# A change to a kernel

A Trainium2 kernel in raw Bass. Each change is traced through the code before it is run; then its result is given, and at the end why.

## The inputs

From the reference program:

~~~python
kernel_name = 'mk_adj_resnorm_d1_adj_128_269211'
_drawn_inputs = setup_inputs
def setup_inputs(seed: int = 0):
    np.random.seed(seed)
    _w = jnp.asarray
    def _rec_inputs():
        import jax
        import jax.numpy as jnp
        _gk = jax.random.key(seed)
        x = -9.806e-05 + 1 * jax.random.normal(jax.random.fold_in(_gk, 1), (8192, 128), jnp.float32)
        _a = jax.random.bernoulli(jax.random.fold_in(_gk, 2), 0.00390625, (8192, 8192))
        _a = jnp.logical_or(_a, jnp.eye(8192, dtype=bool))
        _af = _a.astype(jnp.float32)
        _af = _af * jax.random.uniform(jax.random.fold_in(_gk, 3), (8192, 8192), jnp.float32, 0.05, 1)
        adj = _af
        return x, adj
    x, adj = _rec_inputs()
    def _L0_gnn_setup():
        import jax, jax.numpy as jnp
        import numpy as np
        def _lap_mul(A, x):
            d = 1.0 / jnp.sqrt(jnp.sum(A, axis=-1))
            return d[:, None] * (A @ (d[:, None] * x))
        key = jax.random.key(seed)
        k1, k2, k3, k4, k5, k6 = jax.random.split(key, 6)
        N, D_IN, D_OUT = (4096, 128, 128)
        x = jax.random.normal(k1, (N, D_IN), dtype=jnp.float32)
        A = jax.random.uniform(k2, (N, N), dtype=jnp.float32)
        s1 = 1.0 / np.sqrt(D_IN)
        W1 = jax.random.uniform(k3, (D_IN, D_OUT), minval=-s1, maxval=s1, dtype=jnp.float32)
        b1 = jax.random.uniform(k4, (D_OUT,), minval=-s1, maxval=s1, dtype=jnp.float32)
        W2 = jax.random.uniform(k5, (D_IN, D_OUT), minval=-s1, maxval=s1, dtype=jnp.float32)
        b2 = jax.random.uniform(k6, (D_OUT,), minval=-s1, maxval=s1, dtype=jnp.float32)
        return {'x': x, 'A': A, 'W1': W1, 'b1': b1, 'W2': W2, 'b2': b2, 'sigma': 1, 'k': 4}
    _L0_gnn_all = _L0_gnn_setup()
    _L0_gnn_in = {k: v for k, v in _L0_gnn_all.items() if k in ('W1', 'b1', 'W2', 'b2', )}
    del _L0_gnn_all
    return {
        "x": x,
        "adj": adj,
        "L0_gnn_W1": _L0_gnn_in["W1"],
        "L0_gnn_b1": _L0_gnn_in["b1"],
        "L0_gnn_W2": _L0_gnn_in["W2"],
        "L0_gnn_b2": _L0_gnn_in["b2"],
    }
def setup_inputs(seed=0):
    import zlib
    import numpy as np
    out = dict(_drawn_inputs(seed))
    spreads = {}
    factors = {}
    for name, (base, spread) in spreads.items():
        noise = np.random.default_rng([zlib.crc32(name.encode()), seed]).standard_normal(out[name].shape)
        drawn = base * np.exp(spread * noise) if base else spread * noise
        out[name] = jnp.asarray(drawn.astype(out[name].dtype))
    for name, factor in factors.items():
        out[name] = (out[name] * factor).astype(out[name].dtype)
    return out
~~~

## The kernel

This version passes the check below. Parts that the changes do not touch are left out, as marked.

~~~python
import numpy as np
import concourse.bass as bass
from concourse import mybir
from contextlib import ExitStack
F32 = mybir.dt.float32
F32R = mybir.dt.float32r
U32 = mybir.dt.uint32
ALU = mybir.AluOpType
ACT = mybir.ActivationFunctionType
AX = mybir.AxisListType.X
N, D, P = 8192, 128, 128
T = N // P
BC = 512
B = N // BC
TB = BC // P
KNN, TOP = 4, 8
GT = 8
G = T // GT
HB = 9
HEAVY, LIGHT = 0, 1
EC = 2 * BC
NE = N // EC
SQH = B // 2
SLOTS_A, SLOTS_B = 6, 4
SLOT = TB * BC
PT = 2
PIECE = PT * BC
PIECES = GT // PT
RAW, SPLIT = 3, 2
LN_EPS, D2_EPS, SLOPE = 1e-5, 1e-10, 0.1
C_ID, C_WIN = 0, P
WIN = P + 2 * (SQH - 1)
C_E = C_WIN + WIN
C_MASK = C_E + SQH * P
C_ALL = C_MASK + 2
def constants():
    c = np.zeros((P, C_ALL), np.float32)
    c[:, C_ID:C_ID + P] = np.eye(P)
    c[:, C_WIN + 2 * (SQH - 1):C_WIN + 2 * SQH] = -0.5
    for k in range(SQH):
        c[2 * k:2 * k + 2, C_E + k * P:C_E + (k + 1) * P] = 1.0
    c[0::2, C_MASK] = 1.0
    c[1::2, C_MASK + 1] = 1.0
    return c
def plan_ab():
    one = []
    for b in range(B):
        low = list(range(0, b - b % 2, 2))
        high = list(range(b - b % 2 + 2, B, 2))
        order = []
        while low or high:
            more_high = len(high) * (len(order) + 1) > 0 and len(high) >= len(low)
            order.append((high if more_high else low).pop(0))
        order.append(b - b % 2)
        for q in order:
            one += [(b, q), (b, q + 1)]
    two = [(b, q) for b in reversed(range(B)) for q in range(b + 1, B)]
    return one, two
def build(nc, x, at, W1, b1, W2, b2, consts, out, xs_dram):
    one, two = plan_ab()
    n_one = len(one)
    ctx = ExitStack()
    with ctx:
        top_of = {"next": -(-nc.sbuf_base // 64) * 64}
        def sb(name, shape, dt=F32, at=None):
            if at is None:
                at = top_of["next"]
                top_of["next"] += -(-int(np.prod(shape[1:])) * 4 // 64) * 64
            top_of[name] = at
            return nc.alloc_sbuf_tensor_at(name, shape, dt, offset=at)
        def sem(name):
            return ctx.enter_context(nc.semaphore(name))
        R1 = sb("R1", [P, 2 * N])
        R2 = sb("R2", [P, N])
        ring = sb("ring", [P, SLOTS_B, TB, BC])
        zh = sb("zh", [P, N], F32R)
        zl = sb("zl", [P, N], F32R)
        sqn = sb("sqn", [P, 2, BC], F32R)
        sel = sb("sel", [P, SQH, P], F32R)
        zst = sb("zst", [P, 2, 2, P], F32R)
        ident = sb("ident", [P, P])
        w1 = sb("w1", [P, D])
        w2 = sb("w2", [P, D])
        b1r = sb("b1r", [P, D])
        b2r = sb("b2r", [P, D])
        masks = sb("masks", [P, 2])
        ones = sb("ones", [P, 1])
        rowsum = sb("rowsum", [P, T])
        dsc = sb("dsc", [P, T])
        sq = sb("sq", [P, T])
        d2s = sb("d2s", [P, T])
        sval_t = sb("sval_t", [P, T * KNN])
        tiny = sb("tiny", [P, 5, GT])
        xs = R1[:, 0:N].rearrange("p (t d) -> p t d", d=D)
        pairs = [ring[:, 0:2].rearrange("p s k c -> p (s k) c"), ring[:, 2:4].rearrange("p s k c -> p (s k) c"),
                 R1[:, N:N + 2 * SLOT].rearrange("p (k c) -> p k c", c=BC)]
        slots_a = [pairs[s // 2][:, s % 2 * TB:(s % 2 + 1) * TB] for s in range(SLOTS_A)]
        tmp = R1[:, 2 * N - SLOT:2 * N]
        part = [tmp[:, 0:BC], tmp[:, BC:2 * BC]]
        e_raw = tmp[:, 0:SQH * P]
        y = tmp[:, 0:BC]
        zn = tmp[:, BC:2 * BC].rearrange("p (j d) -> p j d", j=TB)
        window = tmp[:, 2 * BC:2 * BC + WIN]
        junk = tmp[:, 2 * BC + 256:2 * BC + 256 + P]
        z2 = tmp[:, 3 * BC:4 * BC]
        score = [R1[:, 0:N], R1[:, N:2 * N]]
        raw = [ring[:, :].rearrange("p s k c -> p (s k c)")[:, i * PIECE:(i + 1) * PIECE]
               .rearrange("p (k c) -> p k c", k=PT) for i in range(RAW)]
        over = top_of["ring"] + RAW * PIECE * 4
        ah = sb("ah", [P, SPLIT, PT, BC], F32R, at=over)
        al = sb("al", [P, SPLIT, PT, BC], F32R, at=over + SPLIT * PIECE * 4)
        xgh = sb("xgh", [P, GT, D], F32R, at=over + 2 * SPLIT * PIECE * 4)
        acc = R2[:, 0:HB * BC]
        at_ = [HB * BC]
        def cut(n):
            at_[0] += n
            return R2[:, at_[0] - n:at_[0]]
        xg = cut(GT * D).rearrange("p (j d) -> p j d", j=GT)
        flush = cut(BC)
# ... lines 120 to 125 left out
        assert at_[0] + GT * D <= N
        xgl = sb("xgl", [P, GT, D], F32R, at=top_of["R2"] + 4 * at_[0])
        xsc = R1[:, 0:N].rearrange("p (t d) -> p t d", d=D)
        bt = [N]
        def cut1(n):
            bt[0] += n
            return R1[:, bt[0] - n:bt[0]]
        gx = [cut1(TB * KNN * D).rearrange("p (j m d) -> p (j m) d", j=TB, m=KNN) for _ in range(2)]
        gs = [cut1(BC).rearrange("p (j d) -> p j d", j=TB) for _ in range(2)]
        yf = [cut1(BC) for _ in range(2)]
        xb = [cut1(BC).rearrange("p (j d) -> p j d", j=TB) for _ in range(2)]
        res = [cut1(BC).rearrange("p (j d) -> p j d", j=TB) for _ in range(2)]
        small = sb("small", [P, 2 * TB * (2 * KNN + 1 + 6 + 2 + 1)])
        ct = [0]
        def cut2(n):
            ct[0] += n
            return small[:, ct[0] - n:ct[0]]
        gidx = [cut2(TB * KNN).bitcast(U32) for _ in range(2)]
        gval = [cut2(TB * KNN) for _ in range(2)]
        gd2 = [cut2(TB) for _ in range(2)]
        stats = [cut2(TB * 6).rearrange("p (j s) -> p j s", j=TB) for _ in range(2)]
        mv = [cut2(TB * 2).rearrange("p (j s) -> p j s", j=TB) for _ in range(2)]
        rstd = [cut2(TB) for _ in range(2)]
        PS = ctx.enter_context(nc.psum_tensor("PS", [P, 8, BC], F32))
        gate = sem("gate")
        s_const = sem("s_const")
        s_x = sem("s_x")
        ld_a = [sem(f"ld_a{s}") for s in range(SLOTS_A)]
        const_ok = sem("const_ok")
        reduced = sem("reduced")
        summed = sem("summed")
        diag_done = sem("diag_done")
        sums_read = sem("sums_read")
        root_ok = sem("root_ok")
        xs_ok = sem("xs_ok")
        y_saved = sem("y_saved")
        prod2 = sem("prod2")
        y_ok = sem("y_ok")
        zraw = sem("zraw")
        zn_ok = sem("zn_ok")
        sq_ok = sem("sq_ok")
        zt = sem("zt")
        z2_ok = sem("z2_ok")
        zl_ok = sem("zl_ok")
# ... lines 170 to 192 left out
        s_xsc = sem("s_xsc")
        ld_c = [sem(f"ld_c{s}") for s in range(SLOTS_B)]
        prod4 = sem("prod4")
        rounded = sem("rounded")
# ... lines 197 to 199 left out
        def pair(name):
            return [sem(f"{name}_{k}") for k in ("heavy", "light")]
        dve4, fin = pair("dve4"), pair("fin")
        gi_ok = pair("gi_ok")
# ... lines 204 to 216 left out
            def __init__(self, eng, own, base):
                self.eng, self.own, self.base, self.n = eng, own, base, 0
            def __call__(self, ins):
                self.n += 1
                ins.then_inc(self.own, 1)
                self.eng.wait_ge(self.own, self.base + self.n)
        def hold(eng):
            eng.sem_inc(gate, 1)
        def bcast(ap, n):
            return ap.unsqueeze(len(ap.shape)).to_broadcast(list(ap.shape) + [n])
        def newton(link, r, root, y0, a, y1):
            link(nc.vector.reciprocal(y0, root))
            link(nc.vector.tensor_tensor(a, y0, y0, ALU.mult))
            link(nc.vector.tensor_tensor(a, a, r, ALU.mult))
            link(nc.vector.tensor_scalar(a, a, -0.5, 1.5, ALU.mult, ALU.add))
            link(nc.vector.tensor_tensor(y1, y0, a, ALU.mult))
        blocks2 = list(reversed(range(B)))
        last_quad = {}
        for n, (b, q) in enumerate(two):
            last_quad[b] = n + 1
        CHA, CHB = 2, 9
        TWO = HB - (B - HB)
        def is_first(n):
            return isinstance(n, int) and n == 0
        def lights(s):
            return [2 * s, 2 * s + 1] if isinstance(s, int) and s < TWO else [s + TWO]
        LATE, NP = 2, HB * PIECES
        early, late = (HB - LATE) * PIECES, LATE * PIECES
        turn = [[[] for _ in range(NE)] for _ in range(GT)]
        for k in range(late):
            at_k = (2 * k + 1) * NE // late
            turn[at_k // NE][at_k % NE].append((2, early + k))
        for k in range(early):
            at_k = 2 * NE + ((k + 1) * (GT - 2) * NE - 1) // early
            turn[at_k // NE][at_k % NE].append((1, k))
        @block.sync
        def _(sp):
            sp.dma_start(ident[:, :], consts[:, C_ID:C_ID + P]).then_inc(s_const, 16)
            sp.dma_start(e_raw, consts[:, C_E:C_E + SQH * P]).then_inc(s_const, 16)
            sp.dma_start(window, consts[:, C_WIN:C_WIN + WIN]).then_inc(s_const, 16)
            sp.dma_start(masks[:, :], consts[:, C_MASK:C_MASK + 2]).then_inc(s_const, 16)
            sp.dma_start(w1[:, :], W1).then_inc(s_const, 16)
            sp.dma_start(w2[:, :], W2).then_inc(s_const, 16)
            sp.dma_start(b1r[:, :], b1.partition_broadcast(P)).then_inc(s_const, 16)
            sp.dma_start(b2r[:, :], b2.partition_broadcast(P)).then_inc(s_const, 16)
            for n, (b, q) in enumerate(one + two):
                m = n - SLOTS_A
                if m >= n_one:
                    sp.wait_ge(prod2, m - n_one + 1)
                elif m >= 0:
                    sp.wait_ge(summed, m // 2 + 1)
                    if m % B >= B - 2:
                        sp.wait_ge(diag_done, m // B + 1)
                sp.dma_start(slots_a[n % SLOTS_A], at[b, q])\
                  .then_inc(ld_a[n % SLOTS_A], 16)
                if n == 1:
                    sp.dma_start(xs, x.rearrange("(t p) d -> p t d", p=P)).then_inc(s_x, 16)
            sp.wait_ge(prod2, len(two))
            sp.wait_ge(y_ok, B)
            sp.dma_start(xg, x[0:GT * P].rearrange("(t p) d -> p t d", p=P)).then_inc(s_xn, 16)
            def group_loads(g, first):
                for k in range(NP):
                    ib, p = k // PIECES, k % PIECES
                    if not first or k >= RAW:
                        sp.wait_ge(rest, g * NP + (k - RAW + 1))
                    half = p % (TB // PT) * PT
                    src = at[ib, bass.ds(g * (GT // TB) + p // (TB // PT), 1), :, half:half + PT, :]
                    sp.dma_start(raw[k % RAW], src.rearrange("o p k c -> p (o k) c")).then_inc(ld_b[k % RAW], 16)
                    if k == RAW - 1:
                        sp.wait_ge(xg_ok, g + 1)
                        dst = xs_dram[bass.ds(g * GT * P, GT * P)]
                        sp.dma_start(dst.rearrange("(t p) d -> p t d", p=P), xg).then_inc(s_xg, 16)
                        if not (isinstance(g, int) and g == G - 1):
                            sp.wait_ge(s_xg, 16 * (g + 1))
                            src = x[bass.ds((g + 1) * GT * P, GT * P)]
                            sp.dma_start(xg, src.rearrange("(t p) d -> p t d", p=P)).then_inc(s_xn, 16)
            group_loads(0, True)
            with sp.Fori(1, G - 1) as g:
                group_loads(g, False)
            group_loads(G - 1, False)
            sp.wait_ge(s_xg, 16 * G)
            sp.wait_ge(placed, T)
            sp.dma_start(xsc, xs_dram.rearrange("(t p) d -> p t d", p=P)).then_inc(s_xsc, 16)
            sp.wait_ge(prodb, G * NP)
            def step_loads(s, first):
                for h in range(B):
                    slot = h % SLOTS_B
                    if not first or h >= SLOTS_B:
                        sp.wait_ge(prod4, s * B + (h - SLOTS_B + 1))
                    src = at[bass.ds(HB + s, 1), h]
                    sp.dma_start(ring[:, slot], src.rearrange("o p k c -> p (o k) c")).then_inc(ld_c[slot], 16)
            step_loads(0, True)
            with sp.Fori(1, B - HB) as s:
                step_loads(s, False)
        @block.tensor
        def _(pe):
            pe.wait_ge(const_ok, 1)
            started = [0] * B
            for m in range(n_one // 2):
                b = one[2 * m][0]
                prod, sums = PS[:, b % 2], PS[:, 2 + b % 2]
                first_pair, last_pair = 2 * m % B == 0, 2 * m % B == B - 2
                def products(n, q):
                    pe.wait_ge(ld_a[n % SLOTS_A], 16 * (n // SLOTS_A + 1))
                    pe.wait_ge(xs_ok, q + 1)
                    start = started[b] == 0
                    started[b] += 1
                    if start and b >= 2:
                        pe.wait_ge(y_saved, b - 1)
                    for k in range(TB):
                        i = pe.matmul(prod, xs[:, q * TB + k], slots_a[n % SLOTS_A][:, k], start=start and k == 0,
                                      stop=q == b and k == TB - 1)
                    return i
                for n in (2 * m, 2 * m + 1):
                    if one[n][1] < b:
                        products(n, one[n][1])
                pe.wait_ge(reduced, m + 1)
                if first_pair and b >= 2:
                    pe.wait_ge(sums_read, b - 1)
                for j in range(TB):
                    i = pe.matmul(sums[:, j:j + 1], part[m % 2][:, j * P:(j + 1) * P], ones[:, :],
                                  start=first_pair and j == 0, stop=last_pair and j == TB - 1,
                                  skip_group_check=True)
                i.then_inc(summed, 1)
                if last_pair:
                    n = 2 * m + (one[2 * m][1] != b)
                    products(n, b).then_inc(diag_done, 1)
            def z_raw(pi):
                b = blocks2[pi]
                pe.wait_ge(y_ok, pi + 1)
                if pi >= 1:
                    pe.wait_ge(zn_ok, pi)
                for j in range(TB):
                    i = pe.matmul(PS[:, 4, j * P:(j + 1) * P], y[:, j * P:(j + 1) * P], w1[:, :],
                                  start=True, stop=True)
                i.then_inc(zraw, 1)
            def z_transposed(pi):
                pe.wait_ge(zn_ok, pi + 1)
                if pi >= 1:
                    pe.wait_ge(zl_ok, pi)
                    pe.wait_ge(z2_ok, pi)
                for j in range(TB):
                    i = pe.transpose(PS[:, 5, j * P:(j + 1) * P], zn[:, j], ident[:, :])
                i.then_inc(zt, 1)
            def squares(pi):
                b = blocks2[pi]
                k = b % SQH
                pe.wait_ge(z2_ok, pi + 1)
                pe.matmul(PS[:, 6 + b // SQH], window[:, 2 * (SQH - 1 - k):2 * (SQH - 1 - k) + P], z2,
                          start=k == SQH - 1, stop=k == 0).then_inc(sqs, 1)
            n = n_one
            for pi, b in enumerate(blocks2):
                prod = PS[:, pi % 2]
                if pi >= 1:
                    if pi >= 3:
                        pe.wait_ge(y_ok, pi - 1)
                    else:
                        pe.wait_ge(y_saved, B)
                for q in range(b + 1, B):
                    pe.wait_ge(ld_a[n % SLOTS_A], 16 * (n // SLOTS_A + 1))
                    for k in range(TB):
                        i = pe.matmul(prod, xs[:, q * TB + k], slots_a[n % SLOTS_A][:, k],
                                      start=q == b + 1 and k == 0, stop=q == B - 1 and k == TB - 1)
                    i.then_inc(prod2, 1)
                    n += 1
                if pi >= 1:
                    z_raw(pi - 1)
                if pi >= 2:
                    z_transposed(pi - 2)
                if pi >= 3:
                    squares(pi - 3)
            z_raw(B - 1)
            z_transposed(B - 2)
            squares(B - 3)
            z_transposed(B - 1)
            squares(B - 2)
            squares(B - 1)
            def scores(g, j, c, first):
                par = j % 2
                if c == 0:
                    pe.wait_ge(st_ok, 2 * (GT * g + j) + 2)
                if not (first and j == 0 and c < 2):
                    pe.wait_ge(copied, NE * (GT * g + j) + c - 1)
                for h in range(2):
                    cc = 2 * c + h
                    bank = PS[:, 2 * (c % 2) + h]
                    cols = slice(cc * BC, (cc + 1) * BC)
                    pe.matmul(bank, zst[:, par, 0], zh[:, cols], start=True, stop=False)
                    pe.matmul(bank, zst[:, par, 0], zl[:, cols], start=False, stop=False)
                    pe.matmul(bank, zst[:, par, 1], zh[:, cols], start=False, stop=False)
                    i = pe.matmul(bank, sel[:, cc % SQH], sqn[:, cc // SQH], start=False, stop=True)
                i.then_inc(gram, 1)
            def piece(g, k):
                ib, p, s = k // PIECES, k % PIECES, k % SPLIT
                bank = PS[:, 4 + ib % 3]
                if p == 0:
                    if not (isinstance(g, int) and g == 0 and ib < 3):
# ... lines 414 to 426 left out
            def group_pe(g):
                for j in range(GT):
                    for c in range(NE):
                        scores(g, j, c, isinstance(g, int) and g == 0)
                        for back, k in turn[j][c]:
                            if not isinstance(g, int) or g >= back:
                                piece(g - back, k)
# ... lines 434 to 444 left out
            def quads(s, hs):
                for h in hs:
                    slot = h % SLOTS_B
                    pe.wait_ge(ld_c[slot], 16 * ((B // SLOTS_B) * s + h // SLOTS_B + 1))
                    if h == 0 and not is_first(s):
                        pe.wait_ge(yf_ok[HEAVY], s)
                    for kk in range(TB):
                        i = pe.matmul(PS[:, HEAVY], xsc[:, h * TB + kk], ring[:, slot, kk],
                                      start=h == 0 and kk == 0, stop=h == B - 1 and kk == TB - 1)
                    i.then_inc(prod4, 1)
            def gathered(k, n):
                if k == LIGHT and not is_first(n):
                    pe.wait_ge(yf_ok[k], n)
                pe.wait_ge(gs_ok[k], n + 1)
                for j in range(TB):
                    i = pe.matmul(PS[:, k, j * P:(j + 1) * P], gs[k][:, j], ident[:, :],
                                  start=k == LIGHT, stop=True, skip_group_check=True)
                i.then_inc(u_ok[k], 1)
            def times_w2(k, n):
                pe.wait_ge(yf_ok[k], n + 1)
                if not is_first(n):
                    pe.wait_ge(var_ok[k], n)
                for j in range(TB):
                    i = pe.matmul(PS[:, 2 + k, j * P:(j + 1) * P], yf[k][:, j * P:(j + 1) * P], w2[:, :],
                                  start=True, stop=True)
                i.then_inc(v_ok[k], 1)
            def step_pe(s):
# ... lines 472 to 479 left out
                quads(s, [7, 8, 9, 10, 11])
                if len(ls) > 1:
                    gathered(LIGHT, ls[1])
                    quads(s, [12, 13])
                    times_w2(LIGHT, ls[1])
                    quads(s, [14, 15])
                else:
                    quads(s, [12, 13, 14, 15])
                gathered(HEAVY, s)
            for s in range(TWO):
                step_pe(s)
            with pe.Fori(TWO, B - HB) as s:
                step_pe(s)
            times_w2(HEAVY, B - HB - 1)
        @block.scalar
        def _(act):
            for b in range(B):
                act.wait_ge(sums_read, b + 1)
                act.activation(tiny[:, 0, 0:TB], rowsum[:, b * TB:(b + 1) * TB], ACT.Sqrt).then_inc(root_ok, 1)
                act.wait_ge(diag_done, b + 1)
                act.activation(R2[:, b * BC:(b + 1) * BC], PS[:, b % 2], ACT.Copy).then_inc(y_saved, 1)
                if b < B - 1:
                    act.wait_ge(xs_ok, b + 1)
            def z_squares(pi):
                b = blocks2[pi]
                act.wait_ge(zn_ok, pi + 1)
                for j in range(TB):
                    if pi + j:
                        act.wait_ge(sq_ok, TB * pi + j)
                    act.activation(junk, zn[:, j], ACT.Square,
                                   accum_out=sq[:, b * TB + j:b * TB + j + 1]).then_inc(sq_ok, 1)
            def z_split(pi):
                b = blocks2[pi]
                act.wait_ge(zt, pi + 1)
                act.activation(zh[:, b * BC:(b + 1) * BC], PS[:, 5], ACT.Copy)
                if pi >= 1:
                    act.wait_ge(sqs, pi)
                act.activation(z2, PS[:, 5], ACT.Square).then_inc(z2_ok, 1)
            for pi in range(B):
                z_squares(pi)
                z_split(pi)
            def s_of_distances(g):
                act.wait_ge(dist_ok, g + 1)
                act.activation(dist, dist, ACT.Sqrt).then_inc(act3, 1)
                act.wait_ge(act3, g + 1)
                act.activation(near, dist, ACT.Exp, scale=-0.5).then_inc(near_ok, 1)
            def root_of_sums(g):
                act.wait_ge(r2_ok, g + 1)
                act.activation(tiny[:, 1], tiny[:, 0], ACT.Sqrt).then_inc(root2_ok, 1)
            def round_piece(g, k):
                turns = (NP // RAW) * g + k // RAW + 1
                n, k = NP * g + k, k % NP
                act.wait_ge(ld_b[k % RAW], 16 * turns)
                if not (isinstance(g, int) and n < SPLIT):
                    act.wait_ge(prodb, n - SPLIT + 1)
                act.activation(ah[:, k % SPLIT], raw[k % RAW], ACT.Copy).then_inc(rounded, 1)
            def flush_unit(g, ib):
                act.wait_ge(prodb, PIECES * (HB * g + ib + 1))
                if not (isinstance(g, int) and g == 0 and ib == 0):
                    act.wait_ge(added, HB * g + ib)
                act.activation(flush, PS[:, 4 + ib % 3], ACT.Copy).then_inc(flushed, 1)
            def group_act(g):
                first = isinstance(g, int) and g == 0
                for j in range(GT):
                    for c in range(NE):
                        if c == 0 and not (first and j < 2):
                            act.wait_ge(placed, GT * g + j - 1)
                        if c == 0 and first and j == 0:
                            act.wait_ge(prod2, len(two))
                            act.wait_ge(sqs, B)
                        act.wait_ge(gram, NE * (GT * g + j) + c + 1)
                        act.activation(score[j % 2][:, c * EC:(c + 1) * EC],
                                       PS[:, 2 * (c % 2):2 * (c % 2) + 2].rearrange("p b c -> p (b c)"),
                                       ACT.Copy).then_inc(copied, 1)
                        if not first and (j, c) == (1, 1):
                            s_of_distances(g - 1)
# ... lines 556 to 580 left out
            def block_io(k, n, row):
# ... lines 582 to 584 left out
                if k == HEAVY:
                    act.wait_ge(u_ok[k], n + 1)
                    if not is_first(n):
                        act.wait_ge(v_ok[k], n)
                    act.activation(yf[k], PS[:, k], ACT.Copy).then_inc(yf_ok[k], 1)
                act.wait_ge(var_ok[k], n + 1)
                act.activation(rstd[k], mv[k][:, :, 1], ACT.Sqrt).then_inc(std_ok[k], 1)
# ... lines 592 to 594 left out
            def step_act(s):
                for l in lights(s):
                    block_io(LIGHT, l, l * BC)
                block_io(HEAVY, s, (HB + s) * BC)
# ... lines 599 to 605 left out
        def _(pool):
            def stationary(g, j, first):
                if not (first and j < 2):
                    pool.wait_ge(gram, NE * (GT * g + j - 1))
                    hold(pool)
                t = (GT * g + j) * P
                pool.tensor_copy(zst[:, j % 2, 0], zh[:, bass.ds(t, P)]).then_inc(st_ok, 1)
                pool.tensor_copy(zst[:, j % 2, 1], zl[:, bass.ds(t, P)]).then_inc(st_ok, 1)
            def add_unit(g, ib):
                pool.wait_ge(flushed, HB * g + ib + 1)
                cols = acc[:, ib * BC:(ib + 1) * BC]
                pool.tensor_tensor(cols, cols, flush, ALU.add).then_inc(added, 1)
            def rest_of_piece(g, k):
                n, k = NP * g + k, k % NP
                pool.wait_ge(rounded, n + 1)
                pool.tensor_tensor(al[:, k % SPLIT], raw[k % RAW], ah[:, k % SPLIT].bitcast(F32), ALU.subtract)\
                    .then_inc(rest, 1)
# ... lines 623 to 650 left out
            for k in range(NP):
                if k + 1 < NP:
                    rest_of_piece(G - 1, k + 1)
                if k % PIECES == 0:
                    add_unit(*((G - 1, k // PIECES - 1) if k else (G - 2, HB - 1)))
            add_unit(G - 1, HB - 1)
            pool.wait_ge(s_xg, 16 * G)
            def gather(k, n):
                pool.wait_ge(gi_ok[k], n + 1)
                hold(pool)
                for i in range(TB * KNN):
                    pool.indirect_dma_start(
                        gx[k][:, i], None, xs_dram,
                        bass.IndirectOffsetOnAxis(ap=gidx[k][:, i:i + 1], axis=0)).then_inc(s_gx[k], 16)
            gather(LIGHT, 0)
            gather(HEAVY, 0)
            def step_gathers(s):
                for l in lights(s):
                    if not (isinstance(l, int) and l == HB - 1):
                        gather(LIGHT, l + 1)
                if not (isinstance(s, int) and s == B - HB - 1):
                    gather(HEAVY, s + 1)
            for s in range(TWO):
                step_gathers(s)
            with pool.Fori(TWO, B - HB - 1) as s:
                step_gathers(s)
        @block.vector
        def _(v):
            link = Link(v, dve, 0)
            v.memset(ones[:, :], 1.0).then_inc(dve, 1)
            link.n += 1
            v.wait_ge(s_const, 16 * 8)
            link(v.tensor_copy(sel[:, :, :].rearrange("p k m -> p (k m)"), e_raw))
            v.sem_inc(const_ok, 1)
            v.wait_ge(s_x, 16)
            for m in range(n_one // 2):
                b = one[2 * m][0]
                if m >= 2:
                    v.wait_ge(summed, m - 1)
                for n in (2 * m, 2 * m + 1):
                    v.wait_ge(ld_a[n % SLOTS_A], 16 * (n // SLOTS_A + 1))
                v.tensor_reduce(part[m % 2], pairs[m % 3].rearrange("p k c -> p c k"), AX, ALU.add)\
                 .then_inc(reduced, 1)
                if 2 * m % B != B - 2:
                    continue
                v.wait_ge(summed, m + 1)
                cols = slice(b * TB, (b + 1) * TB)
                v.tensor_copy(rowsum[:, cols], PS[:, 2 + b % 2, 0:TB]).then_inc(sums_read, 1)
                v.wait_ge(sums_read, b + 1)
                v.wait_ge(root_ok, b + 1)
                newton(link, rowsum[:, cols], tiny[:, 0, 0:TB], tiny[:, 1, 0:TB], tiny[:, 2, 0:TB], dsc[:, cols])
                v.tensor_tensor(xs[:, cols], xs[:, cols], bcast(dsc[:, cols], D), ALU.mult).then_inc(xs_ok, 1)
            def make_y(pi):
                b = blocks2[pi]
                v.wait_ge(y_saved, B if b == B - 1 else B)
                if pi == 0:
                    v.wait_ge(summed, n_one // 2)
                else:
                    v.wait_ge(zraw, pi)
                cols = R2[:, b * BC:(b + 1) * BC]
                if b == B - 1:
                    v.tensor_copy(y, cols).then_inc(y_ok, 1)
                else:
                    v.wait_ge(prod2, last_quad[b])
                    v.tensor_tensor(y, cols, PS[:, pi % 2], ALU.add).then_inc(y_ok, 1)
            def make_z(pi):
                b = blocks2[pi]
                v.wait_ge(zraw, pi + 1)
                if pi >= 1:
                    v.wait_ge(zt, pi)
                    v.wait_ge(sq_ok, TB * pi)
                for j in range(TB):
                    t = b * TB + j
                    i = v.scalar_tensor_tensor(zn[:, j], PS[:, 4, j * P:(j + 1) * P], dsc[:, t:t + 1], b1r[:, :],
                                               ALU.mult, ALU.add)
                link(i)
                v.scalar_tensor_tensor(zn, zn, SLOPE, zn, ALU.mult, ALU.max).then_inc(zn_ok, 1)
            def make_zl(pi):
                b = blocks2[pi]
                cols = slice(b * BC, (b + 1) * BC)
                v.wait_ge(z2_ok, pi + 1)
                v.tensor_tensor(zl[:, cols], PS[:, 5], zh[:, cols].bitcast(F32), ALU.subtract).then_inc(zl_ok, 1)
            for pi in range(B):
                make_y(pi)
# ... lines 735 to 741 left out
            for h in range(2):
                hi = tmp[:, h * BC:(h + 1) * BC]
                link(v.tensor_copy(sqn[:, h], PS[:, 6 + h]))
                link(v.tensor_tensor(hi, PS[:, 6 + h], sqn[:, h].bitcast(F32), ALU.subtract))
                link(v.tensor_scalar(hi, hi, masks[:, 1:2], None, ALU.mult))
                link(v.scalar_tensor_tensor(sqn[:, h], sqn[:, h].bitcast(F32), masks[:, 0:1], hi, ALU.mult, ALU.add))
            v.sem_inc(sqn_ok, 1)
            K3 = GT + CHA + CHB
            def base3(g):
                return K3 * g - (0 if is_first(g) else CHA + CHB)
            def find(g, j):
                before = 0 if is_first(g) else CHA if j == 0 else CHA + CHB
                v.wait_ge(copied, NE * (GT * g + j + 1))
                hold(v)
                v.max(top[:, j], score[j % 2]).then_inc(dve3, 1)
                v.wait_ge(dve3, base3(g) + before + j + 1)
                hold(v)
                v.max_index(place[:, j], top[:, j], score[j % 2]).then_inc(placed, 1)
            def chain_a(g):
                lk = Link(v, dve3, base3(g + 1))
                v.wait_ge(placed, GT * (g + 1))
                lk(v.tensor_scalar(dist, top[:, :, 0:KNN], -2.0, None, ALU.mult))
                lk(v.tensor_tensor(dist, dist, bcast(sq[:, bass.ds(g * GT, GT)], KNN), ALU.add))
                assert lk.n == CHA
                v.tensor_scalar(dist, dist, 0.0, D2_EPS, ALU.max, ALU.add).then_inc(dist_ok, 1)
                hold(v)
                v.tensor_copy(sidx[:, bass.ds(g * GT, GT)], place[:, :, 0:KNN]).then_inc(idx_ok, 1)
                v.wait_ge(idx_ok, g + 1)
                hold(v)
            def chain_b(g, behind):
# ... lines 772 to 774 left out
                lk(v.tensor_reduce(tiny[:, 2], near, AX, ALU.add))
                v.tensor_tensor(tiny[:, 0], tiny[:, 2], rowsum[:, tiles], ALU.add).then_inc(r2_ok, 1)
                v.wait_ge(r2_ok, g + 1)
                hold(v)
# ... lines 779 to 791 left out
            def group_dve(g):
                if not is_first(g):
                    chain_a(g - 1)
                find(g, 0)
                if not is_first(g):
                    chain_b(g - 1, 1)
                for j in range(1, GT):
                    find(g, j)
# ... lines 800 to 804 left out
            LKF, LKD = 2, 7
            v.wait_ge(added, HB * G)
            def fetch(k, n):
                lk = Link(v, dve4[k], LKF * n)
                tiles = bass.ds(((HB + n) if k == HEAVY else n) * TB, TB)
                if not is_first(n):
                    v.wait_ge(gs_ok[k], n)
                hold(v)
                lk(v.tensor_copy(gidx[k], sidx[:, tiles].rearrange("p t m -> p (t m)")))
                hold(v)
                lk(v.tensor_copy(gval[k], sval[:, tiles].rearrange("p t m -> p (t m)")))
                assert lk.n == LKF
                v.sem_inc(gi_ok[k], 1)
            def weigh(k, n):
                v.wait_ge(s_gx[k], 16 * TB * KNN * (n + 1))
                i = v.tensor_tensor(gx[k], gx[k], bcast(gval[k], D), ALU.mult)
                i.then_inc(wt_ok[k], 1)
                v.wait_ge(wt_ok[k], n + 1)
                if not is_first(n):
                    v.wait_ge(u_ok[k], n)
                v.tensor_reduce(gs[k], gx[k].rearrange("p (j m) d -> p j d m", m=KNN), AX, ALU.add)\
                 .then_inc(gs_ok[k], 1)
            def finish(k, n):
                lk = Link(v, fin[k], LKD * n)
                ib = (HB + n) if k == HEAVY else n
                if k == LIGHT:
                    v.wait_ge(u_ok[k], n + 1)
                    if not is_first(n):
                        v.wait_ge(v_ok[k], n)
                    v.tensor_tensor(yf[k], PS[:, k], acc[:, bass.ds(n * BC, BC)], ALU.add).then_inc(yf_ok[k], 1)
                hold(v)
                lk(v.tensor_copy(gd2[k], d2s[:, bass.ds(ib * TB, TB)]))
# ... lines 837 to 850 left out
                lk(i)
                v.tensor_scalar(mv[k][:, :, 1], mv[k][:, :, 1], LN_EPS, None, ALU.add).then_inc(var_ok[k], 1)
                v.wait_ge(std_ok[k], n + 1)
                lk(v.reciprocal(rstd[k], rstd[k]))
# ... lines 855 to 864 left out
            def step_dve(s):
                for l in lights(s):
                    weigh(LIGHT, l)
                    if not (isinstance(l, int) and l == HB - 1):
                        fetch(LIGHT, l + 1)
                    finish(LIGHT, l)
                weigh(HEAVY, s)
                if not (isinstance(s, int) and s == B - HB - 1):
                    fetch(HEAVY, s + 1)
                finish(HEAVY, s)
# ... lines 875 to 879 left out
def kernel(x, adj, L0_gnn_W1, L0_gnn_b1, L0_gnn_W2, L0_gnn_b2):
# ... lines 881 to 883 left out
    at = np.ascontiguousarray(adj.reshape(B, BC, T // TB, TB, P).transpose(0, 2, 4, 3, 1))
# ... lines 885 to 891 left out
    ins = {k: nc.dram_tensor(k, a.shape, F32, kind="ExternalInput").ap() for k, a in arrays.items()}
    out = nc.dram_tensor("out", (N, D), F32, kind="ExternalOutput").ap()
    xs_dram = nc.dram_tensor("xs_dram", (N, D), F32, kind="Internal").ap()
# ... lines 895 to 898 left out
~~~

## The check

Each version is built for the chip and then run in the instruction-level simulator with its race detector on. The run must end, and the outputs must be finite and agree with the reference within bounds. A version can fail by a data race, a semaphore race, a deadlock, NaN or inf, wrong values, a read of memory that it has not written, or a refusal by the build. The simulator fills memory that was never written with NaN and refuses most reads of bytes that still belong to an earlier tile. The race detector takes semaphore waits and drains, with what follows from them, as order. Queue order serves between TensorE's matmuls and transposes, except in the row-tile case below; on another engine it does not order a compute instruction's write after an earlier compute instruction's read, whatever the distance. It also counts as data races, when nothing orders them, two engines on one PSUM bank and 32-partition quadrant, reads included; two matmuls from different row tiles of one tiling mode into one bank and quadrant; and two Pool instructions in which different Q7 cores both read or both write the same 16 partitions, the cores being counted from each operand's start partition. A wait on an engine's compute instruction covers its earlier compute instructions. Most reads of SBUF or PSUM bytes last written under another tensor's name are refused, padding included.

## Change 1, to the kernel above

~~~diff
--- before.py
+++ after.py
@@ -21,7 +21,11 @@
 EC = 2 * BC
 NE = N // EC
 SQH = B // 2
-SLOTS_A, SLOTS_B = 6, 4
+SLOTS_A, SLOTS_B = 14, 4
+SLOTS_2 = 6
+YB = 7
+DEFER = (0, 1, 2, 2, 3, 3, 3, 2, 2, 1, 0, 0, 0, 0, 0, 0)
+AHEAD = 3
 SLOT = TB * BC
 PT = 2
 PIECE = PT * BC
@@ -42,23 +46,52 @@
     c[0::2, C_MASK] = 1.0
     c[1::2, C_MASK + 1] = 1.0
     return c
+def held(b):
+    return range(b - DEFER[b], b)
 def plan_ab():
-    one = []
+    loads, products, closed = [], [], {}
     for b in range(B):
-        low = list(range(0, b - b % 2, 2))
-        high = list(range(b - b % 2 + 2, B, 2))
+        keep = [q for q in range(b + 1, B) if b in held(q)]
+        low = list(range(b))
+        high = [q for q in range(b + 1, B) if q not in keep]
         order = []
         while low or high:
             more_high = len(high) * (len(order) + 1) > 0 and len(high) >= len(low)
             order.append((high if more_high else low).pop(0))
-        order.append(b - b % 2)
-        for q in order:
-            one += [(b, q), (b, q + 1)]
-    two = [(b, q) for b in reversed(range(B)) for q in range(b + 1, B)]
-    return one, two
+        order += keep[::-1] + [b]
+        loads.append(order)
+    for b in range(B):
+        on_arrival = [q for q in loads[b] if q < b]
+        ahead = sum(q < b - 1 for q in loads[b][:AHEAD + 1])
+        late = [] if b == 0 else [(b - 1, b - 1)] + [(r, b - 1) for r in reversed(held(b - 1))]
+        products.append([(b, q) for q in on_arrival[:ahead]] + late + [(b, q) for q in on_arrival[ahead:]])
+    products.append([(B - 1, B - 1)] + [(r, B - 1) for r in held(B - 1)])
+    two = [(b, q) for b in reversed(range(B)) for q in range(b + 1, B) if b not in held(q)]
+    return loads, products, two
 def build(nc, x, at, W1, b1, W2, b2, consts, out, xs_dram):
-    one, two = plan_ab()
+    loads, products, two = plan_ab()
+    one = [(b, q) for b in range(B) for q in loads[b]]
     n_one = len(one)
+    load_at = {bq: n for n, bq in enumerate(one)}
+    flat = [bq for part_ in products for bq in part_]
+    prod_at = {bq: n + 1 for n, bq in enumerate(flat)}
+    closed = {b: max(prod_at[bq] for bq in flat if bq[0] == b) for b in range(B)}
+    def left(n):
+        b, q = one[n]
+        if (b, q) not in prod_at:
+            return n + 2
+        return n + 3 if q < b else B * (q + 1) + AHEAD + 4
+    slot_of, turn_of, before_of, now = [], [], [], [None] * SLOTS_A
+    uses = [0] * SLOTS_A
+    for n in range(n_one + len(two)):
+        may = range(SLOTS_A) if n < n_one else range(SLOTS_2)
+        key = [(-1 if now[k] is None else left(now[k]) if now[k] < n_one else now[k] + 3, k) for k in may]
+        k = min(key)[1]
+        slot_of.append(k)
+        before_of.append(now[k])
+        uses[k] += 1
+        turn_of.append(16 * uses[k])
+        now[k] = n
     ctx = ExitStack()
     with ctx:
         top_of = {"next": -(-nc.sbuf_base // 64) * 64}
@@ -92,11 +125,14 @@
         sval_t = sb("sval_t", [P, T * KNN])
         tiny = sb("tiny", [P, 5, GT])
         xs = R1[:, 0:N].rearrange("p (t d) -> p t d", d=D)
-        pairs = [ring[:, 0:2].rearrange("p s k c -> p (s k) c"), ring[:, 2:4].rearrange("p s k c -> p (s k) c"),
-                 R1[:, N:N + 2 * SLOT].rearrange("p (k c) -> p k c", c=BC)]
-        slots_a = [pairs[s // 2][:, s % 2 * TB:(s % 2 + 1) * TB] for s in range(SLOTS_A)]
+        cache = sb("cache", [P, SLOTS_A - SLOTS_2, TB, BC], at=top_of["zh"])
+        slots_a = [ring[:, k] for k in range(SLOTS_B)]
+        slots_a += [R1[:, N + k * SLOT:N + (k + 1) * SLOT].rearrange("p (k c) -> p k c", c=BC) for k in range(2)]
+        slots_a += [cache[:, k] for k in range(SLOTS_A - SLOTS_2)]
+        total = R1[:, N + 2 * SLOT:N + 3 * SLOT]
         tmp = R1[:, 2 * N - SLOT:2 * N]
-        part = [tmp[:, 0:BC], tmp[:, BC:2 * BC]]
+        half = tmp[:, 0:2 * BC]
+        part = tmp[:, 3 * BC:4 * BC]
         e_raw = tmp[:, 0:SQH * P]
         y = tmp[:, 0:BC]
         zn = tmp[:, BC:2 * BC].rearrange("p (j d) -> p j d", j=TB)
@@ -152,9 +188,10 @@
         s_x = sem("s_x")
         ld_a = [sem(f"ld_a{s}") for s in range(SLOTS_A)]
         const_ok = sem("const_ok")
-        reduced = sem("reduced")
+        rows_added = sem("rows_added")
+        part_ok = sem("part_ok")
         summed = sem("summed")
-        diag_done = sem("diag_done")
+        prod1 = sem("prod1")
         sums_read = sem("sums_read")
         root_ok = sem("root_ok")
         xs_ok = sem("xs_ok")
@@ -260,15 +297,14 @@
             sp.dma_start(b1r[:, :], b1.partition_broadcast(P)).then_inc(s_const, 16)
             sp.dma_start(b2r[:, :], b2.partition_broadcast(P)).then_inc(s_const, 16)
             for n, (b, q) in enumerate(one + two):
-                m = n - SLOTS_A
-                if m >= n_one:
+                m = before_of[n]
+                if m is not None and m >= n_one:
                     sp.wait_ge(prod2, m - n_one + 1)
-                elif m >= 0:
-                    sp.wait_ge(summed, m // 2 + 1)
-                    if m % B >= B - 2:
-                        sp.wait_ge(diag_done, m // B + 1)
-                sp.dma_start(slots_a[n % SLOTS_A], at[b, q])\
-                  .then_inc(ld_a[n % SLOTS_A], 16)
+                elif m is not None:
+                    sp.wait_ge(rows_added, (B - 1) * (m // B) + max(m % B, 1))
+                    if one[m] in prod_at:
+                        sp.wait_ge(prod1, prod_at[one[m]])
+                sp.dma_start(slots_a[slot_of[n]], at[b, q]).then_inc(ld_a[slot_of[n]], 16)
                 if n == 1:
                     sp.dma_start(xs, x.rearrange("(t p) d -> p t d", p=P)).then_inc(s_x, 16)
             sp.wait_ge(prod2, len(two))
@@ -312,35 +348,29 @@
         def _(pe):
             pe.wait_ge(const_ok, 1)
             started = [0] * B
-            for m in range(n_one // 2):
-                b = one[2 * m][0]
-                prod, sums = PS[:, b % 2], PS[:, 2 + b % 2]
-                first_pair, last_pair = 2 * m % B == 0, 2 * m % B == B - 2
-                def products(n, q):
-                    pe.wait_ge(ld_a[n % SLOTS_A], 16 * (n // SLOTS_A + 1))
-                    pe.wait_ge(xs_ok, q + 1)
-                    start = started[b] == 0
-                    started[b] += 1
-                    if start and b >= 2:
-                        pe.wait_ge(y_saved, b - 1)
-                    for k in range(TB):
-                        i = pe.matmul(prod, xs[:, q * TB + k], slots_a[n % SLOTS_A][:, k], start=start and k == 0,
-                                      stop=q == b and k == TB - 1)
-                    return i
-                for n in (2 * m, 2 * m + 1):
-                    if one[n][1] < b:
-                        products(n, one[n][1])
-                pe.wait_ge(reduced, m + 1)
-                if first_pair and b >= 2:
-                    pe.wait_ge(sums_read, b - 1)
-                for j in range(TB):
-                    i = pe.matmul(sums[:, j:j + 1], part[m % 2][:, j * P:(j + 1) * P], ones[:, :],
-                                  start=first_pair and j == 0, stop=last_pair and j == TB - 1,
-                                  skip_group_check=True)
+            def product(b, q):
+                n = load_at[b, q]
+                first = started[b] == 0
+                started[b] += 1
+                pe.wait_ge(ld_a[slot_of[n]], turn_of[n])
+                pe.wait_ge(xs_ok, q + 1)
+                if first and b >= YB:
+                    pe.wait_ge(y_saved, b - YB + 1)
+                for k in range(TB):
+                    i = pe.matmul(PS[:, b % YB], xs[:, q * TB + k], slots_a[slot_of[n]][:, k],
+                                  start=first and k == 0, stop=prod_at[b, q] == closed[b] and k == TB - 1)
+                i.then_inc(prod1, 1)
+            for b in range(B):
+                for r, q in products[b]:
+                    product(r, q)
+                pe.wait_ge(part_ok, b + 1)
+                if b >= 1:
+                    pe.wait_ge(sums_read, b)
+                for j in range(TB):
+                    i = pe.matmul(PS[:, YB, j:j + 1], part[:, j * P:(j + 1) * P], ones[:, :], start=True, stop=True)
                 i.then_inc(summed, 1)
-                if last_pair:
-                    n = 2 * m + (one[2 * m][1] != b)
-                    products(n, b).then_inc(diag_done, 1)
+            for r, q in products[B]:
+                product(r, q)
             def z_raw(pi):
                 b = blocks2[pi]
                 pe.wait_ge(y_ok, pi + 1)
@@ -372,11 +402,12 @@
                         pe.wait_ge(y_ok, pi - 1)
                     else:
                         pe.wait_ge(y_saved, B)
-                for q in range(b + 1, B):
-                    pe.wait_ge(ld_a[n % SLOTS_A], 16 * (n // SLOTS_A + 1))
+                qs = [q for r, q in two if r == b]
+                for q in qs:
+                    pe.wait_ge(ld_a[slot_of[n]], turn_of[n])
                     for k in range(TB):
-                        i = pe.matmul(prod, xs[:, q * TB + k], slots_a[n % SLOTS_A][:, k],
-                                      start=q == b + 1 and k == 0, stop=q == B - 1 and k == TB - 1)
+                        i = pe.matmul(prod, xs[:, q * TB + k], slots_a[slot_of[n]][:, k],
+                                      start=q == qs[0] and k == 0, stop=q == qs[-1] and k == TB - 1)
                     i.then_inc(prod2, 1)
                     n += 1
                 if pi >= 1:
@@ -493,11 +524,15 @@
             times_w2(HEAVY, B - HB - 1)
         @block.scalar
         def _(act):
+            saved = 0
             for b in range(B):
                 act.wait_ge(sums_read, b + 1)
                 act.activation(tiny[:, 0, 0:TB], rowsum[:, b * TB:(b + 1) * TB], ACT.Sqrt).then_inc(root_ok, 1)
-                act.wait_ge(diag_done, b + 1)
-                act.activation(R2[:, b * BC:(b + 1) * BC], PS[:, b % 2], ACT.Copy).then_inc(y_saved, 1)
+                while saved < B and all(q <= b for r, q in flat if r == saved):
+                    act.wait_ge(prod1, closed[saved])
+                    act.activation(R2[:, saved * BC:(saved + 1) * BC], PS[:, saved % YB], ACT.Copy)\
+                       .then_inc(y_saved, 1)
+                    saved += 1
                 if b < B - 1:
                     act.wait_ge(xs_ok, b + 1)
             def z_squares(pi):
@@ -683,29 +718,43 @@
             link(v.tensor_copy(sel[:, :, :].rearrange("p k m -> p (k m)"), e_raw))
             v.sem_inc(const_ok, 1)
             v.wait_ge(s_x, 16)
-            for m in range(n_one // 2):
-                b = one[2 * m][0]
-                if m >= 2:
-                    v.wait_ge(summed, m - 1)
-                for n in (2 * m, 2 * m + 1):
-                    v.wait_ge(ld_a[n % SLOTS_A], 16 * (n // SLOTS_A + 1))
-                v.tensor_reduce(part[m % 2], pairs[m % 3].rearrange("p k c -> p c k"), AX, ALU.add)\
-                 .then_inc(reduced, 1)
-                if 2 * m % B != B - 2:
-                    continue
-                v.wait_ge(summed, m + 1)
+            def add_quad(b, i):
+                n = B * b + i
+                if i == 1:
+                    v.wait_ge(ld_a[slot_of[n - 1]], turn_of[n - 1])
+                else:
+                    v.wait_ge(rows_added, (B - 1) * b + i - 1)
+                v.wait_ge(ld_a[slot_of[n]], turn_of[n])
+                other = slots_a[slot_of[n - 1]] if i == 1 else total.rearrange("p (k c) -> p k c", c=BC)
+                v.tensor_tensor(total.rearrange("p (k c) -> p k c", c=BC), other, slots_a[slot_of[n]], ALU.add)\
+                 .then_inc(rows_added, 1)
+            def add_tiles(b):
+                v.wait_ge(rows_added, (B - 1) * (b + 1))
+                link(v.tensor_tensor(half, total[:, 0:2 * BC], total[:, 2 * BC:4 * BC], ALU.add))
+                v.tensor_tensor(part, half[:, 0:BC], half[:, BC:2 * BC], ALU.add).then_inc(part_ok, 1)
+            def read_sums(b):
+                v.wait_ge(summed, b + 1)
+                v.tensor_copy(rowsum[:, b * TB:(b + 1) * TB], PS[:, YB, 0:TB]).then_inc(sums_read, 1)
+            def scale_xs(b):
                 cols = slice(b * TB, (b + 1) * TB)
-                v.tensor_copy(rowsum[:, cols], PS[:, 2 + b % 2, 0:TB]).then_inc(sums_read, 1)
                 v.wait_ge(sums_read, b + 1)
                 v.wait_ge(root_ok, b + 1)
                 newton(link, rowsum[:, cols], tiny[:, 0, 0:TB], tiny[:, 1, 0:TB], tiny[:, 2, 0:TB], dsc[:, cols])
                 v.tensor_tensor(xs[:, cols], xs[:, cols], bcast(dsc[:, cols], D), ALU.mult).then_inc(xs_ok, 1)
+            for b in range(B):
+                for i in range(1, B):
+                    add_quad(b, i)
+                    if b >= 1 and i == 1:
+                        read_sums(b - 1)
+                    if b >= 1 and i == 2:
+                        scale_xs(b - 1)
+                add_tiles(b)
+            read_sums(B - 1)
+            scale_xs(B - 1)
             def make_y(pi):
                 b = blocks2[pi]
-                v.wait_ge(y_saved, B if b == B - 1 else B)
-                if pi == 0:
-                    v.wait_ge(summed, n_one // 2)
-                else:
+                v.wait_ge(y_saved, B)
+                if pi >= 1:
                     v.wait_ge(zraw, pi)
                 cols = R2[:, b * BC:(b + 1) * BC]
                 if b == B - 1:
~~~

### Trace

1. The hunks, in order.
 - Constants: `SLOTS_A` becomes 14, with `SLOTS_2 = 6`, `YB = 7`, `DEFER` and `AHEAD = 3`.
 - `plan_ab` returns per-block loads, products and a shorter `two`; `held(b)` names rows whose quad (r,b) stays resident.
 - `build` precomputes `load_at`, `prod_at`, `closed`, `slot_of`, `turn_of`, `before_of`.
 - Buffers: `cache` (8 slots) at `zh`; `total`, `half`, `part` in R1.
 - Semaphores: `rows_added`, `part_ok`, `prod1` replace `reduced`, `diag_done`; eight more `ld_a`.
 - SP: reload waits. PE: `product`, banks 0 to 6, sums in bank 7; phase two uses `qs`.
 - ScalarE: `saved` loop. VectorE: `add_quad`, `add_tiles`, `read_sums`, `scale_xs`; `make_y` loses a wait.

2. Plan. held(1)={0}, held(2)={0,1}, held(3)={1,2}, held(4)={1,2,3}, held(5)={2,3,4}, held(6)={3,4,5}, held(7)={5,6}, held(8)={6,7}, held(9)={8}; the rest are empty. Block 0 loads 3..15, then 2, 1, 0: 16 quads. Block 15 loads 0..15. Products number 136 + 19 = 155, and `two` has 120 - 19 = 101. Every pair (b,q) therefore falls in exactly one of `flat` and `two`. Could `qs` be empty where `qs[0]` is used? held(15) is empty, so each b < 15 keeps q = 15; for b = 15 the loop body never runs. `last_quad` comes from the same `two`, so b = 14 gets 1 and the counts follow the new list.

3. Addresses. SLOT is 2048 words. Cache is 8 x 8192 B = 65536 B, exactly zh plus zl at 32768 B each, both multiples of 64. `slots_a[4]`, `[5]` are R1 words 8192..12287, `total` 12288..14335, `tmp` from 14336. In tmp, `half` is 0..1023, `window` 1024..1165, `part` 1536..2047. `half` covers `e_raw`, but `link(v.tensor_copy(sel...` waits for that read first. `window` is untouched.

4. Are bytes under the name `cache` later read as zh or zl? `z_split` writes each zh block before `make_zl` reads it behind `z2_ok`, and `make_zl` writes zl. The printed Gram reads come after this phase, through zh and zl. The first zh write waits `zt`, a PE transpose after all phase-one matmuls; PE had waited `zn_ok`, so VectorE's cache reads are covered as well. Phase two loads only slots 0 to 5. Closed.

5. Reloads. For load m at index i of block b, SP waits `rows_added` >= 15b + max(i,1). Index 0 is read by add 1, index 15 by add 15, whose total is 15b+15. If PE uses the quad, SP also waits `prod1` at `prod_at`, incremented by the quad's last matmul. Load 14 = (0,2) or its neighbour in that list takes slot 0 by key 2 and waits `rows_added` >= 1. Can one `ld_a[slot]` have two DMAs in flight? No: the next DMA follows `rows_added`, which follows VectorE's wait for the full count of the previous one. In phase two `prod2` plays that part, after PE's own `ld_a` wait. The Trainium skill's DMA page warns about shared semaphores with overlapping DMAs; none overlap here.

6. Correction to step 5: block 0 order is 3..15 at indices 0..12, then 2 at 13, 1 at 14, 0 at 15, so load 14 is (0,1). The wait value is the same.

7. VectorE chain. `add_quad(b,1)` reads two landed slots and writes `total`; later trips wait `rows_added` at 15b+i-1, so each in-place add follows the last. `add_tiles` waits 15(b+1); its first add goes through `link`, so the next block's write of `total` follows that read. The second add reads `half`; may block b+1 overwrite `half` or `part` too soon? `read_sums(b)` at i = 1 of b+1 waits `summed` >= b+1, which PE raises after `part_ok` and after reading `part`. That orders both. The final `read_sums(15)` does the same before `make_y` writes y over `half`, so the dropped wait is redundant. z2 over `part` follows `zt`.

8. Sums bank. PE writes columns 0..3 of bank 7 with start and stop on each. Each start clears only written bits, not data, per the Trainium skill's PSUM page, and no group accumulates. PE waits `sums_read` >= b; VectorE waits `summed`. No two engines meet on bank 7. Squares reuse it only after `y_ok`.

9. Row banks. Row r opens in products[r] (row 0 in products[1]) and closes at latest in products[r+4], since held reaches q = r+3. Row 7 waits `y_saved` >= 1, row 15 >= 9: row b-7 copied. ScalarE waits `prod1` >= `closed[saved]`, the very last product of that row, and `stop` falls there. Rows open together occupy different banks. Phase two at pi = 1 waits `y_saved` 16, and `z_raw(0)` follows `y_ok`, behind the same wait.

10. Can ScalarE, PE and VectorE block each other? ScalarE at iteration b issues `root_ok` b+1 before waiting products with q <= b. These run in products[b+1] after the ahead products, needing `xs_ok` b+1, which VectorE gives after its index 2 add. A row opening there needs rows up to b-6 saved, which happened by iteration b-3. No cycle.

11. Can SP stall because too many slots are held? Release of column b needs loads through index 3 of block b+1. Occupied at the end of block b: b=2: 1+2+2+2+1=8; b=3: 1+2+3+2+1=9; b=4: 1+3+3+2=9; b=5: 1+3+3+1=8. So at least 5 of 14 slots rotate, and four loads are needed. At block 5, keys of nonheld block-4 quads are at most 64+12+3=79; column 4's keys are 87, so indices 0..3 take nonheld slots. Index 5 takes index 0's slot (key 82 or 83); index 3 has by then been issued, so column 4's products can proceed whichever side of `late` that quad lies. At the end, phase-two loads wait only on phase one or earlier phase-two products, which PE consumes in load order.

12. xs scaling: `product` waits `xs_ok` q+1; phase two follows the last one, value 16. `tiny[:, 0]` is rewritten by ScalarE only after `xs_ok` b+1. Semaphores grow by nine net; the full count is in lines left out. The omitted block_io, chain_b, finish, group_act, group_pool, kernel, piece and step_pe parts belong to later stages and are not judged.

13. Weighing. No open fault remains from the printed lines. The riskiest new access is the held quads in `cache` over zh and zl with slot reuse; `sp.wait_ge(prod1, prod_at[one[m]])` and the `zt` wait in `z_split` close it. The remaining doubt is in the slot schedule, where the margin is one slot. The forecast is a pass.

Verdict before the run: it passes the check (chance of passing: 83 in 100).

### Result

The version passed the check. It also gave the right result on a Trainium2 chip.

## Why change 1 passed

A near version deadlocked:

~~~text
DeadlockException: Deadlock detected!
simulate(): machine quiescent with 8 timeline(s) still parked — deadlock:
  Core 0: DVE waits for SP, SP waits for DVE.
  The program has branches, so an instruction said to be still to come may never run.
  Core 0: DVE is stuck at I-10890 (TensorTensor, kernel.py:729): ld_a2 (Sem105) is 112 and must be >= 128. SP I-179 (DMACopy, kernel.py:307) would add 16, but SP is stuck at it; 35 more instructions would add to it.
  Core 0: SP is stuck at I-179 (DMACopy, kernel.py:307): rows_added (Sem118) is 45 and must be >= 46. DVE I-10890 (TensorTensor, kernel.py:729) would add 1, but DVE is stuck at it; 194 more instructions would add to it.
[cut]
~~~

From that version to this one:

~~~diff
--- before.py
+++ after.py
@@ -25,5 +25,5 @@
 SLOTS_2 = 6
 YB = 7
-DEFER = (0, 1, 2, 3, 4, 5, 4, 3, 2, 1, 0, 0, 0, 0, 0, 0)
+DEFER = (0, 1, 2, 2, 3, 3, 3, 2, 2, 1, 0, 0, 0, 0, 0, 0)
 AHEAD = 3
 SLOT = TB * BC
@@ -63,5 +63,5 @@
     for b in range(B):
         on_arrival = [q for q in loads[b] if q < b]
-        ahead = min(AHEAD, max(len(on_arrival) - 1, 0))
+        ahead = sum(q < b - 1 for q in loads[b][:AHEAD + 1])
         late = [] if b == 0 else [(b - 1, b - 1)] + [(r, b - 1) for r in reversed(held(b - 1))]
         products.append([(b, q) for q in on_arrival[:ahead]] + late + [(b, q) for q in on_arrival[ahead:]])
~~~

Phase one is riskiest where held quads fill the slots. `add_quad(b,1)` needs index 0 and index 1 together, so index 1 must not be assigned index 0's slot: the reload waits `rows_added >= 15b+1`, which that same add produces.

The near version did this at block 3. Its `rows_added` stood at 45 = 15*3. SP waited for 46 before the load that would raise `ld_a2` from 112 to 128, and the add that gives 46 waited for that 128. Its `DEFER` of 3, 4, 5, 4 for blocks 3 to 6 explains it. Entering block 3, columns 2, 3, 4 and 5 keep three quads each and column 6 one: 13 of 14 slots. Index 0 (n = 48) takes the last slot with key 50; column 2's keys are 16*3+3+4 = 55, so `min(key)` picks index 0's own slot.

In this version `DEFER = (0, 1, 2, 2, 3, 3, 3, 2, 2, 1, ...` keeps 3+2+2+1 = 8 there and at most 9 anywhere, so at least five slots rotate. Column b-1 is freed once `scale_xs(b-1)` has run after add 2 of block b, and PE has passed any `ahead` products.

The deciding rule, that a slot's reader must not need the load waiting to overwrite it, comes from the code; the message names both parties.

The trace in hindsight. The forecast was right. Step 11 decided it: its occupancies 8, 9, 9, 8 recount correctly and leave five slots. Its "four loads are needed" is false for the tight block 5: the first four loads are all high, `ahead` is 0, and `scale_xs(4)` follows add 2, so three loads are needed. Step 13's "the margin is one slot" is therefore at least two. Step 5's "(0,2) or its neighbour" is (0,1), as step 6 corrects. The pass settles the slot-schedule doubt for this plan. The semaphore total rested on left-out lines, and the build accepted it.

To carry over. When a static plan lets some loads stay resident in a shared ring, count the slots still rotating at each block's start and check that two loads consumed by one instruction never get the same slot.
